# A change to a kernel

A Trainium2 kernel in raw Bass. Each change is traced through the code before it is run; then its result is given, and at the end why.

## The inputs

From the reference program:

~~~python
kernel_name = 'mk_vit_tower_cls_d1_tok_img1024_r4_804c13'
~~~

The reference program's inputs, by name, type and shape:

~~~text
x: float32 [32, 256, 64, 2]
cls_tok: float32 [1, 1, 256]
L0_tok_log_dt: float32 [256]
L0_tok_inv_A_real: float32 [256, 64]
L0_tok_A_imag: float32 [256, 64]
L0_tok_B_ri: float32 [256, 64, 2]
L0_attn_ln_w: float32 [256]
L0_attn_ln_b: float32 [256]
L0_attn_Wq: float32 [256, 1024]
L0_attn_Wkv: float32 [256, 2048]
L0_attn_q_gamma: float32 [16, 1, 64]
L0_attn_k_gamma: float32 [16, 1, 64]
L0_attn_Wo: float32 [1024, 256]
L0_ffn_Win: float32 [256, 64]
L0_ffn_bin_: float32 [64]
L0_ffn_W1: float32 [64, 16]
L0_ffn_b1: float32 [64, 16]
L0_ffn_W2: float32 [64, 16]
L0_ffn_b2: float32 [64]
L0_ffn_Wout: float32 [64, 256]
L0_ffn_bout: float32 [256]
~~~

## The kernel

This version passes the check below. Parts that the changes do not touch are left out, as marked.

~~~python
from contextlib import ExitStack
import concourse.bass as bass
from concourse import mybir
F32 = mybir.dt.float32
F16 = mybir.dt.float16
I32 = mybir.dt.int32
RMAX = bass.bass_isa.ReduceOp.max
ALU = mybir.AluOpType
ACT = mybir.ActivationFunctionType
AX = mybir.AxisListType
BATCHES = 32
P = 128
SEQ = 256
DIM = 256
NST = 64
HEADS, DH = 16, 64
INNER = HEADS * DH
TT = SEQ // P
LC = DIM // P
PAIRS = INNER // P
GROUPS = 4
M, MI = 64, 16
LN_EPS = 1e-5
RMS_EPS = 1e-8
HALVES = 4
STEP = DIM // HALVES
NC = 32
CHUNK = 16
QC, KC, VC, UC = 0, INNER, 2 * INNER, 3 * INNER
WCOLS = 3 * INNER + 2 * HEADS
class At:
    def __init__(self, add, reg=None, mul=0):
        self.add, self.reg, self.mul = add, reg, mul
    def __add__(self, n):
        return At(self.add + n, self.reg, self.mul)
    @property
    def parity(self):
        return self.add % 2
    @property
    def half(self):
        return At(self.add // 2, self.reg, self.mul // 2)
    def times(self, k):
        return self.add * k if self.reg is None else self.reg * (self.mul * k) + self.add * k
def wait(eng, sem, b, per, n):
    const = b.add * per + n
    if b.reg is None:
        if const > 0:
            eng.wait_ge(sem, const)
    else:
        assert const > 0
        eng.wait_ge(sem, b.reg * (b.mul * per) + const)
class Steps:
    def __init__(self, eng, sem, per):
        self.eng, self.sem, self.per, self.b, self.n = eng, sem, per, At(0), 0
    def begin(self, b):
        self.b, self.n = b, 0
    def did(self, ins):
        self.n += 1
        ins.then_inc(self.sem, 1)
    def settle(self):
        wait(self.eng, self.sem, self.b, self.per, self.n)
    def end(self):
        assert self.n == self.per, (self.n, self.per)
def token_program(nc, psum, ident, x, log_dt, inv_a, a_imag, b_ri, tokens):
    chunks = P // CHUNK
    ctx = ExitStack()
    with ctx:
        def sb(name, shape):
            return ctx.enter_context(nc.sbuf_tensor(name, shape, F32))
        def sem(name):
            return ctx.enter_context(nc.semaphore(name))
# ... lines 72 to 114 left out
        def _(sp):
# ... lines 116 to 127 left out
            with sp.Fori(0, chunks) as k:
                for j in range(jobs):
                    sp.wait_ge(ko_ready, k * jobs + (j + 1))
                    g, half = j // 2, j % 2
                    for a in range(HALVES):
                        dst = tokens[:, bass.ds(k * CHUNK + (g * P + half * 8), 8), a * STEP:(a + 1) * STEP]
# ... lines 134 to 157 left out
        def _(pe):
# ... lines 159 to 170 left out
            def product(k):
                par = k.parity
                wait(pe, cp_ready, k, 1, 1)
                wait(pe, qp_ready, k, 1, 1)
                for j in range(jobs):
                    g, half = j // 2, j % 2
# ... lines 177 to 191 left out
        def _(dve):
# ... lines 193 to 252 left out
            def stationary(k):
                par = k.parity
# ... lines 255 to 277 left out
        def _(pool):
# ... lines 279 to 282 left out
            for par in range(2):
                pool.memset(qp[par][:, 0, :, 0:1], 1.0).then_inc(pool_step, 1)
                pool.memset(qp[par][:, 1, :, 0:1], 0.0).then_inc(pool_step, 1)
            pool.wait_ge(pool_step, 5)
            pool.wait_ge(powers_ready, 1)
            first, per = 5, 2 + 5 * 6 - 1
            def moving(k):
# ... lines 290 to 295 left out
                wait(pool, pool_step, k, per, first + n)
                for i in range(1, 6):
# ... lines 298 to 303 left out
                    wait(pool, pool_step, k, per, first + n + 2)
                    pool.tensor_tensor(q[:, 0, :, m:2 * m], u[0], u[1], ALU.subtract).then_inc(pool_step, 1)
                    wait(pool, pool_step, k, per, first + n + 3)
                    pool.tensor_tensor(u[0], s[0], d[1], ALU.mult).then_inc(pool_step, 1)
                    pool.tensor_tensor(u[1], s[1], d[0], ALU.mult).then_inc(pool_step, 1)
                    wait(pool, pool_step, k, per, first + n + 5)
                    last = pool.tensor_tensor(q[:, 1, :, m:2 * m], u[0], u[1], ALU.add)
                    if i < 5:
                        last.then_inc(pool_step, 1)
                        wait(pool, pool_step, k, per, first + n + 6)
# ... lines 314 to 323 left out
class Weights:
    def __init__(self, nc, ctx):
        def sb(name, shape, dtype=F32):
            return ctx.enter_context(nc.sbuf_tensor(name, shape, dtype))
# ... lines 328 to 332 left out
        self.wo = sb("wo", [P, PAIRS, DIM])
# ... lines 334 to 348 left out
        self.half = sb("half", [P, 2 * HEADS])
def class_program(nc, psum, ident, wt, cls_tok, ln_w, ln_b, wq, wkv, q_gamma, k_gamma, wo,
                  w_in, b_in, w1, b1, w2, b2, w_out, b_out):
    ctx = ExitStack()
    with ctx:
        def sb(name, shape):
            return ctx.enter_context(nc.sbuf_tensor(name, shape, F32))
        def sem(name):
            return ctx.enter_context(nc.semaphore(name))
        stats = sb("c_stats", [P, 6])
        mv = sb("c_mv", [P, 2])
        rstd = sb("c_rstd", [P, 1])
        xn = sb("c_xn", [P, DIM])
# ... lines 362 to 373 left out
        var_ready = sem("c_var_ready")
        rstd_ready = sem("c_rstd_ready")
# ... lines 376 to 388 left out
        def _(sp):
            n = 0
            def load(dst, src):
                nonlocal n
                n += 1
                sp.dma_start(dst, src).then_inc(loaded, 16)
# ... lines 395 to 414 left out
        def _(pool):
            pool.memset(wt.half[:, :], -0.5).then_inc(pool_step, 1)
# ... lines 417 to 419 left out
            pool.wait_ge(var_ready, 1)
            pool.tensor_tensor(rstd[:, :], mv[:, 1:2], wt.half[:, 0:1], ALU.pow).then_inc(rstd_ready, 1)
            pool.wait_ge(ss_ready, 1)
            pool.tensor_tensor(rr[:, :, :].rearrange("p a h -> p (a h)"),
                               ss[:, :, :].rearrange("p a h -> p (a h)"), wt.half[:, :], ALU.pow).then_inc(rr_ready, 1)
        @block.tensor
        def _(pe):
# ... lines 427 to 437 left out
            for src, bank in ((wt.v_cls, (0, 7)), (tmp, (1, 2))):
                for c in range(PAIRS):
                    nc.tensor.transpose(psum[bank[c // 4]][:, (c % 4) * P:(c % 4 + 1) * P],
                                        src[:, c * P:(c + 1) * P], ident[:, :]).then_inc(pe_step, 1)
# ... lines 442 to 449 left out
        def _(dve):
# ... lines 451 to 455 left out
            tt, ts = nc.vector.tensor_tensor, nc.vector.tensor_scalar
# ... lines 457 to 467 left out
            ts(mv[:, 1:2], mv[:, 1:2], 1.0 + LN_EPS, LN_EPS * LN_EPS, ALU.mult, ALU.add).then_inc(var_ready, 1)
# ... lines 469 to 484 left out
            dve.wait_ge(rstd_ready, 1)
            link(ts(xn[:, :], wt.cls[:, :], mv[:, 0:1], rstd[:, 0:1], ALU.subtract, ALU.mult))
            link(tt(xn[:, :], xn[:, :], wt.ln_w[:, :], ALU.mult))
            tt(xn[:, :], xn[:, :], wt.ln_b[:, :], ALU.add).then_inc(xn_ready, 1)
# ... lines 489 to 497 left out
            ts(ss[:, :, :], ss[:, :, :], 1.0 / DH, RMS_EPS, ALU.mult, ALU.add).then_inc(ss_ready, 1)
# ... lines 499 to 502 left out
            ts(tmp[:, :], tmp[:, :], float(DH), None, ALU.mult).then_inc(rows_ready, 1)
# ... lines 504 to 519 left out
            dve.wait_ge(pe_step, LC + 6 + 2 * PAIRS)
# ... lines 521 to 533 left out
            dve.wait_ge(pe_step, LC + 6 + 2 * PAIRS + 1)
            link(nc.vector.tensor_copy(wt.scc[:, :], psum[3][0:HEADS, 0:1]))
            dve.wait_ge(pe_step, LC + 6 + 2 * PAIRS + 2)
            link(nc.vector.tensor_copy(wt.z[:, :], psum[4][0:HEADS, 0:DIM]))
# ... lines 538 to 551 stand in the diff
    HIGH_PARTS += 2 if _n[0] == "k" else 1
    HIGH_COUNT[_n] = HIGH_PARTS
PARTS = ((0, 0), (0, 1), (1, 0))
# ... lines 555 to 562 stand in the diff
        self.engine = {name: e for name, _, e in table}
        self.at = {name: i for i, (name, _, _) in enumerate(table)}
        self.count = {e: sum(x[2] == e for x in table) for e in ("act", "dve")}
    def in_slot(self, slot, engine=None):
        return [n for n, s, e in self.table if s == slot and (engine is None or e == engine)]
    def bank(self, name):
        return self.banks[self.at[name] % len(self.banks)]
    def wait_ready(self, eng, b, name):
        wait(eng, self.ready, b, len(self.table), self.at[name] + 1)
    def wait_copied(self, eng, b, name):
        i = self.at[name]
        e = self.table[i][2]
        wait(eng, self.freed[e], b, self.count[e], sum(x[2] == e for x in self.table[:i + 1]))
    def wait_bank(self, eng, b, name):
        i = self.at[name] - len(self.banks)
        if len(self.table) % len(self.banks) and i < 0:
            for j in range(len(self.table) - len(self.banks), len(self.table)):
                self.wait_copied(eng, b + -1, self.table[j][0])
            return
        if i < 0:
            self.wait_copied(eng, b + -1, self.table[i][0])
        else:
            self.wait_copied(eng, b, self.table[i][0])
def image_program(nc, psum, ident, ident16, wt, tokens, xb, pcc, out):
    ctx = ExitStack()
    with ctx:
        def sb(name, shape, dtype=F32):
            return ctx.enter_context(nc.sbuf_tensor("i_" + name, shape, dtype))
        def two(name, shape, dtype=F32):
            return [sb(f"{name}{i}", shape, dtype) for i in range(2)]
        def sem(name):
            return ctx.enter_context(nc.semaphore(name))
        x = two("x", [P, TT, DIM])
        carrier = sb("carrier", [P, 1])
        bn = sb("bn", [P, TT, 6])
        mv = sb("mv", [P, TT, 2])
        rstd = sb("rstd", [P, TT])
        xn = two("xn", [P, TT, DIM])
        xnt = sb("xnt", [P, LC, SEQ])
        xnt16 = sb("xnt16", [P, 2, LC, SEQ], F16)
        qs = sb("qs", [P, TT, INNER])
        ks = sb("ks", [P, TT, INNER])
        sq = two("sq", [P, 512])
# ... lines 606 to 612 left out
        lc = sb("lc", [P, TT, HEADS])
# ... lines 614 to 627 left out
        e16 = [sb(f"e16_{i}", [P, 2, TT, SEQ], F16) for i in range(PART_BUFS)]
# ... lines 629 to 636 left out
        ot = sb("ot", [P, PAIRS, SEQ])
        pclst = sb("pclst", [HEADS, SEQ])
# ... lines 639 to 645 left out
        relu = [sb(f"relu{i}", [P, P]) for i in range(4)]
        g = sb("g", [P, P])
        y = two("y", [P, TT, DIM])
# ... lines 649 to 655 stand in the diff
                 "group_step",]
        s = {n: sem("i_" + n) for n in names}
        x_loaded, stored = ([sem(f"i_{n}{p}") for p in range(2)] for n in ("x_loaded", "stored"))
        front = Jobs(FRONT, [psum[5], psum[6]], s["front_ready"],
                     {"act": s["front_copied_act"], "dve": s["front_copied_dve"]})
# ... lines 661 to 684 stand in the diff
                backwork(At(BATCHES - 1), slot)
        block = ctx.enter_context(nc.Block())
        @block.sync
        def _(sp):
            def load(b):
                wait(sp, s["xr_copied"], b, 1, -1)
                sp.dma_start(x[b.parity][:, :, :],
                             tokens[bass.ds(b.times(1), 1), :, :].rearrange("b (t p) l -> p (b t) l", p=P)
                             ).then_inc(x_loaded[b.parity], 16)
            def store(b):
                back.wait_copied(sp, b, "y")
                sp.dma_start(out[bass.ds(b.times(1), 1), 1:, :].rearrange("b (t p) l -> p (b t) l", p=P),
                             y[b.parity][:, :, :]).then_inc(stored[b.parity], 16)
# ... lines 698 to 705 left out
            load(At(BATCHES - 1))
            for b in range(BATCHES - 4, BATCHES):
                store(At(b))
            for p in range(2):
                sp.wait_ge(stored[p], 16 * (BATCHES // 2))
        @block.gpsimd
        def _(pool):
# ... lines 713 to 772 stand in the diff
                hi, lo = (e16[h % PART_BUFS][:, i, :, :].rearrange("p t k -> p (t k)") for i in range(2))
# ... lines 774 to 780 stand in the diff
            def scores(b, h):
                par, pair, rows = b.parity, h // 2, slice((h % 2) * DH, (h % 2 + 1) * DH)
                if h == 0:
                    front.wait_copied(pe, b, "qt3")
                    front.wait_copied(pe, b, "kt3")
                wait(pe, s["exp_done"], b, 2 * HEADS, 2 * (h - 1))
# ... lines 787 to 790 left out
                last.then_inc(s["scores_ready"], 1)
            def transpose_probs(b, h):
                wait(pe, s["elo_ready"], b, HEADS, h + 1)
# ... lines 794 to 800 left out
                last.then_inc(s["pt_ready"], 1)
# ... lines 802 to 811 left out
            def attention(b, slot, last=False):
# ... lines 813 to 820 left out
            def front_job(b, name):
                par, bank = b.parity, front.bank(name)
                front.wait_bank(pe, b, name)
# ... lines 824 to 829 left out
                elif name[0] in "kqv" and name[1] in "01":
                    half, t = int(name[1]), int(name[2])
                    col = {"q": QC, "k": KC, "v": VC}[name[0]] + half * 512
                    if name == "k00":
                        front.wait_copied(pe, b, "xt")
# ... lines 835 to 842 left out
                elif name[:2] in ("kt", "qt"):
                    j = int(name[2])
                    if name[0] == "k":
                        wait(pe, s["kn_ready"], b, 4, 2 * (j // 2) + 2)
                        src = ks
                    else:
                        front.wait_copied(pe, b, f"q{j // 2}1")
                        src = qs
# ... lines 851 to 859 left out
                elif name == "pc":
                    wait(pe, s["cp_ready"], b, 1, 1)
                    for t in range(TT):
                        last = mm(bank[:, t * HEADS:(t + 1) * HEADS], cp[:, t * P:(t + 1) * P],
                                  ident[0:HEADS, 0:HEADS], start=True, stop=True)
                elif name == "xb":
                    front.wait_copied(pe, b, "pc")
                    for c in range(LC):
                        for t in range(TT):
# ... lines 869 to 874 stand in the diff
                if name[:2] == "ot":
                    j = int(name[2])
                    wait(pe, s["o_copied"], b, GROUPS, j + 1)
                    for pr in range(2):
                        for t in range(TT):
                            lo = (2 * j + pr) * P
                            last = tr(bank[:, (pr * TT + t) * P:(pr * TT + t + 1) * P], o[:, t, lo:lo + P],
                                      ident[:, :])
                elif name == "pt":
# ... lines 884 to 896 stand in the diff
                        for t in range(TT):
                            last = tr(bank[:, (c * TT + t) * P:(c * TT + t + 1) * P], h1[:, t, c * P:(c + 1) * P],
                                      ident[:, :])
                elif name == "s":
                    for c in range(LC):
                        last = mm(bank[:, 0:SEQ], wt.w_in[:, c, :], yt[:, c, :], start=(c == 0), stop=(c == LC - 1))
                elif name == "y":
                    wait(pe, s["gate_summed"], b, MI + 1, MI + 1)
                    for t in range(TT):
                        last = mm(bank[:, t * DIM:(t + 1) * DIM], g[:, :], wt.w_out[:, t, :],
                                  start=True, stop=True)
# ... lines 908 to 914 stand in the diff
            def attention(b, slot, last=False):
                h = slot
                if h % 4 == 0 and not (b.reg is None and b.add == 0 and h == 0):
                    pb, q = (b, h // 4 - 1) if h else (b + -1, GROUPS - 1)
                    wait(act, s["arg_ready"], pb, GROUPS, q + 1)
                    cols = slice(4 * q, 4 * q + 4)
                    run(ecls[:, :, cols], earg[:, :, cols], ACT.Exp).then_inc(s["ecls_ready"], 1)
                if last:
                    return
                wait(act, s["nbias_ready"], b, 2 * HEADS, 2 * h + 2)
                wait(act, s["elo_ready"], b, HEADS, h + 1 - EXP_BUFS)
                for t in range(TT):
# ... lines 927 to 932 stand in the diff
                    front.wait_ready(act, b, name)
                    if name[0] == "v":
                        half, t = int(name[1]), int(name[2])
                        run(v[par][:, 0, t, half * 512:half * 512 + 512], bank[:, :], ACT.Copy).then_inc(s["xhi_ready"], 1)
                    elif name[0] == "q":
                        j = int(name[2])
                        run(qt[par][:, 0, 2 * j:2 * j + 2, :].rearrange("p c t -> p (c t)"), bank[:, :],
                            ACT.Copy).then_inc(s["xhi_ready"], 1)
                    else:
                        for pr in range(2):
                            c = 2 * int(name[2]) + pr
                            run(kt[par][:, 0, c, :], bank[:, pr * SEQ:(pr + 1) * SEQ], ACT.Copy,
                                scale=wt.gam[:, c:c + 1]).then_inc(s["xhi_ready"], 1)
                    return
                front.wait_ready(act, b, name)
# ... lines 948 to 953 stand in the diff
                    ins = run(ce[:, :], bank[0:HEADS, 0:SEQ], ACT.Exp, bias=ncm[:, 0:1], accum_out=cs[:, 0:1])
                ins.then_inc(s["front_copied_act"], 1)
                if name == "lc":
                    run(cse[:, :], wt.scc[:, :], ACT.Exp, bias=ncm[:, 0:1]).then_inc(s["cse_ready"], 1)
            def back_job(b, name):
                bank = back.bank(name)
                back.wait_ready(act, b, name)
                if name == "s":
                    for t in range(TT):
                        rows = slice(t * M, (t + 1) * M)
                        ins = run(st[rows, :], bank[rows, t * P:(t + 1) * P], ACT.Identity, bias=wt.b_in[rows, 0:1])
                        if t == 0:
                            ins.then_inc(s["relu_ready"], 1)
                else:
                    j = int(name[2])
                    ins = run(ot[:, 2 * j:2 * j + 2, :].rearrange("p c t -> p (c t)"), bank[:, :], ACT.Copy)
                ins.then_inc(s["back_copied_act"], 1)
# ... lines 971 to 981 stand in the diff
            images(act, attention,
                   lambda b, slot: [front_job(b, n) for n in front.in_slot(slot)
                                    if front.engine[n] == "act" or n in SPLIT], back_work)
        @block.vector
        def _(dve):
# ... lines 987 to 992 stand in the diff
                    step.did(nc.vector.bn_stats(stats[:, t, :], src[:, t, :]))
                step.settle()
                step.did(nc.vector.memset(carrier[:, :], 0.0))
                for t in range(TT):
                    step.did(nc.vector.bn_aggr(mean_var[:, t, :], stats[:, t, :]))
                step.settle()
                return mean_var[:, :, 1]
            def max_and_bias(b, h):
                wait(dve, s["scores_ready"], b, HEADS, h + 1)
                for t in range(TT):
                    wait(dve, s["nbias_ready"], b, 2 * HEADS, 2 * h + t - 1)
                    ts(scaled[t][:, :], psum[h % 2][:, t * SEQ:(t + 1) * SEQ], nrq[:, t, h:h + 1],
                       nru[:, t, h:h + 1], ALU.mult, ALU.min,
                       accum_out=nb[:, t, h:h + 1]).then_inc(s["nbias_ready"], 1)
                if h % 4 == 3:
# ... lines 1008 to 1017 stand in the diff
                nc.vector.tensor_copy(pt[h % 2][:, :, :, :].rearrange("p i k q -> p (i k q)"),
                                      psum[2 + h % 2][:, :].bitcast(F16)).then_inc(s["pt_copied"], 1)
# ... lines 1020 to 1030 left out
            def attention(b, slot, last=False):
                started = b.reg is not None or b.add > 0
                if slot == 0 and not last:
                    at.begin(b)
                    wait(dve, s["rq_ready"], b, 1, 1)
                    wait(dve, s["arg_ready"], b, GROUPS, 0)
                    at.did(ts(nrq[:, :, :], rq[b.parity][:, :, :], -1.0, None, ALU.mult))
                    at.settle()
                    at.did(tt(nru[:, :, :], nrq[:, :, :], u[b.parity][:, :, HEADS:], ALU.mult))
                    at.settle()
                    at.did(ts(nrq[:, :, :], nrq[:, :, :], wt.unscale[:, 0:1], None, ALU.mult))
                    at.settle()
# ... lines 1043 to 1054 stand in the diff
                elif slot % 4 == (AV_LAG - 1) % 4 and slot > AV_LAG and not last:
                    output_group(b, (slot - AV_LAG - 3) // 4)
                if slot == 7 and not last:
                    back.wait_copied(dve, b + -1, "wo")
                    nc.vector.tensor_copy(xr[:, :, :], x[b.parity][:, :, :]).then_inc(s["xr_copied"], 1)
            def front_job(b, name):
                par, bank = b.parity, front.bank(name)
                front.wait_ready(dve, b, name)
# ... lines 1063 to 1073 left out
                elif name in SPLIT:
                    wait(dve, s["xhi_ready"], b, HIGH_PARTS, HIGH_COUNT[name])
                    if name[0] == "v":
                        half, t = int(name[1]), int(name[2])
# ... lines 1078 to 1083 left out
                    else:
                        for pr in range(2):
                            c = 2 * int(name[2]) + pr
                            ins = nc.vector.scalar_tensor_tensor(kt[par][:, 1, c, :], bank[:, pr * SEQ:(pr + 1) * SEQ],
                                                                 wt.gam[:, c:c + 1], kt[par][:, 0, c, :],
                                                                 ALU.mult, ALU.subtract)
                            if pr == 0:
                                fs.did(ins)
                elif name == "pc":
                    ins = nc.vector.tensor_copy(cpt[:, :, :].rearrange("p t h -> p (t h)"), bank[:, 0:TT * HEADS])
                else:
# ... lines 1095 to 1114 stand in the diff
                                            AX.X, ALU.add).then_inc(s["square_summed"], 1)
                    if n % 4 == 3:
# ... lines 1117 to 1132 stand in the diff
                    fs.did(nc.vector.reciprocal(cinv[:, :], csum[:, :]))
                    fs.settle()
                    fs.did(tt(pcc[:, bass.ds(b.times(1), 1)], cse[:, :], cinv[:, :], ALU.mult))
                    ts(cp[:, :], ce[:, :], cinv[:, 0:1], None, ALU.mult).then_inc(s["cp_ready"], 1)
                for n in front.in_slot(slot, "dve"):
                    front_job(b, n)
                if slot == 15:
                    fs.end()
            def back_work(b, slot):
                if slot == 0:
                    bs.begin(b)
# ... lines 1144 to 1150 stand in the diff
                       xr[:, :, :].rearrange("p t l -> p (t l)"), ALU.add).then_inc(s["back_copied_dve"], 1)
# ... lines 1152 to 1169 stand in the diff
                            ins = ts(g[:, :], relu[0][:, :], wt.w2[:, 0:1], wt.b2[:, 0:1], ALU.mult, ALU.add)
                        else:
                            ins = nc.vector.scalar_tensor_tensor(g[:, :], relu[i % 4][:, :], wt.w2[:, i:i + 1], g[:, :],
                                                                 ALU.mult, ALU.add)
                        ins.then_inc(s["gate_summed"], 1)
                if slot == 15:
                    back.wait_ready(dve, b, "y")
                    wait(dve, s["hb_ready"], b, 1, 1)
                    yv = y[b.parity]
# ... lines 1179 to 1186 stand in the diff
    with ctx:
        def sb(name, shape):
            return ctx.enter_context(nc.sbuf_tensor("r_" + name, shape, F32))
        def sem(name):
            return ctx.enter_context(nc.semaphore("r_" + name))
        pc = sb("pc", [B, HEADS])
        up = sb("up", [B, 1])
        oc = sb("oc", [B, INNER])
        ot = sb("ot", [P, PAIRS, B])
        h1 = sb("h1", [B, DIM])
        bn = sb("bn", [B, 6])
        mv = sb("mv", [B, 2])
        rstd = sb("rstd", [B, 1])
# ... lines 1200 to 1206 left out
        oc_ready, ot_ready, var_ready, rstd_ready = sem("oc_ready"), sem("ot_ready"), sem("var_ready"), sem("rstd_ready")
        z_ready, zt_ready, g_ready, y_ready, stored = (sem(n) for n in ("z_ready", "zt_ready", "g_ready", "y_ready", "stored"))
# ... lines 1209 to 1215 left out
        def _(pool):
            pool.wait_ge(var_ready, 1)
            pool.tensor_tensor(rstd[:, :], mv[:, 1:2], wt.half[0:B, 0:1], ALU.pow).then_inc(rstd_ready, 1)
        @block.tensor
        def _(pe):
            mm, tr = nc.tensor.matmul, nc.tensor.transpose
# ... lines 1222 to 1236 left out
            pe.wait_ge(z_ready, 1)
# ... lines 1238 to 1245 left out
            mm(psum[7][0:B, 0:DIM], g[:, :], wt.w_out[0:M, 0, :], start=True, stop=True).then_inc(pe_step, 1)
# ... lines 1247 to 1255 left out
        def _(dve):
# ... lines 1257 to 1261 left out
            tt, ts = nc.vector.tensor_tensor, nc.vector.tensor_scalar
# ... lines 1263 to 1270 left out
            ts(oc[:, :], oc[:, :], up[:, 0:1], None, ALU.mult).then_inc(oc_ready, 1)
            dve.wait_ge(pe_step, 3)
            nc.vector.tensor_copy(ot[:, :, :].rearrange("p c b -> p (c b)"), psum[3][:, 0:PAIRS * B]).then_inc(ot_ready, 1)
# ... lines 1274 to 1277 left out
            ts(mv[:, 1:2], mv[:, 1:2], LN_EPS, None, ALU.add).then_inc(var_ready, 1)
            dve.wait_ge(rstd_ready, 1)
            ts(z[:, :], h1[:, :], mv[:, 0:1], rstd[:, 0:1], ALU.subtract, ALU.mult).then_inc(z_ready, 1)
# ... lines 1281 to 1293 left out
            tt(y[:, :], psum[7][0:B, 0:DIM], h1[:, :], ALU.add).then_inc(y_ready, 1)
def tower(nc, x, cls_tok, log_dt, inv_a, a_imag, b_ri, ln_w, ln_b, wq, wkv, q_gamma, k_gamma, wo,
          w_in, b_in, w1, b1, w2, b2, w_out, b_out, out):
    tokens = nc.dram_tensor("tokens", (NC, SEQ, DIM), F32, kind="Internal").ap()
    ctx = ExitStack()
    with ctx:
        psum = [ctx.enter_context(nc.psum_tensor(f"bank{i}", [P, 512], F32)) for i in range(8)]
# ... lines 1301 to 1317 left out
        wt = Weights(nc, ctx)
# ... lines 1319 to 1321 left out
        xb = ctx.enter_context(nc.sbuf_tensor("xb", [P, BATCHES, LC * HEADS], F32))
# ... lines 1323 to 1343 left out
~~~

## The check

Each version is built for the chip and then run in the instruction-level simulator with its race detector on. The run must end, and the outputs must be finite and agree with the reference within bounds. A version can fail by a data race, a semaphore race, a deadlock, NaN or inf, wrong values, a read of memory that it has not written, or a refusal by the build. The simulator fills memory that was never written with NaN and refuses most reads of bytes that still belong to an earlier tile.

## Change 1, to the kernel above

~~~diff
--- before.py
+++ after.py
@@ -538,14 +538,24 @@
             link(ts(wt.wo[:, :, :], wt.wo[:, :, :], wt.unscale[:, 1:2], None, ALU.mult))
             link(ts(wt.gam[:, :], wt.gam[:, :], wt.unscale[:, 1:2], None, ALU.mult))
 LOADS = 9 + 2 * 7
-FRONT = [("xt", 3, "dve"),
-         ("k00", 3, "act"), ("k01", 4, "act"), ("k10", 5, "act"), ("k11", 6, "act"), ("u", 6, "dve"),
-         ("q00", 7, "act"), ("q01", 8, "act"), ("q10", 9, "act"), ("q11", 10, "act"),
-         ("lc", 11, "act"), ("v00", 11, "dve"), ("kt0", 11, "dve"),
-         ("v01", 12, "dve"), ("kt1", 12, "dve"),
-         ("v10", 13, "dve"), ("kt2", 13, "dve"), ("qt0", 13, "dve"), ("pc", 13, "dve"),
-         ("v11", 14, "dve"), ("kt3", 14, "dve"), ("qt1", 14, "dve"),
-         ("qt2", 15, "dve"), ("qt3", 15, "dve"), ("xb", 15, "dve")]
+FRONT = [("xt", 0, "dve"),
+         ("k00", 1, "act"), ("k01", 1, "act"), ("k10", 2, "act"), ("k11", 2, "act"),
+         ("u", 3, "dve"), ("q00", 3, "act"),
+         ("lc", 6, "act"),
+         ("q01", 7, "act"), ("kt0", 7, "dve"), ("kt1", 7, "dve"),
+         ("q10", 8, "act"), ("kt2", 8, "dve"), ("kt3", 8, "dve"),
+         ("pc", 9, "dve"), ("q11", 9, "act"), ("qt0", 9, "dve"),
+         ("v00", 10, "dve"), ("qt1", 10, "dve"),
+         ("v01", 11, "dve"), ("qt2", 11, "dve"),
+         ("v10", 12, "dve"), ("qt3", 12, "dve"),
+         ("v11", 13, "dve"), ("xb", 14, "dve")]
+SUM_SLOTS = (2, 2, 3, 3, 4, 8, 9, 10)
+RK_SLOT, RQ_SLOT = 4, 11
+SCALE_SLOTS = (5, 6)
+LC_SLOT = 6
+PRE_SLOT = 11
+WO_SLOTS = (4, 5, 6)
+GATE_SLOT = 11
 SPLIT = [n for n, _, _ in FRONT if n[0] == "v" or n[:2] in ("kt", "qt")]
 HIGH_COUNT, HIGH_PARTS = {}, 0
 for _n in SPLIT:
@@ -555,8 +565,7 @@
 EXP_BUFS, PART_BUFS = 2, 4
 PT_LAG, AV_LAG = 2, 3
 BACK = [("ot0", 0, "act"), ("ot1", 1, "act"), ("ot2", 2, "act"), ("ot3", 3, "act"), ("pt", 3, "dve"),
-        ("wo", 4, "dve"), ("z2t", 8, "dve"), ("s", 9, "act"), ("y", 15, "dve")]
-OT3_SLOT = 3
+        ("wo", 6, "dve"), ("z2t", 9, "dve"), ("s", 10, "act"), ("y", 15, "dve")]
 class Jobs:
     def __init__(self, table, banks, ready, freed):
         self.table, self.banks, self.ready, self.freed = table, banks, ready, freed
@@ -649,7 +658,7 @@
         names = ["var_ready", "rstd_ready", "z_ready", "xn_ready", "front_ready",
                  "front_copied_act", "front_copied_dve", "square_ready", "square_summed", "mean_ready", "rk_ready",
                  "rq_ready", "kn_ready", "lc_ready", "cmax_ready", "cse_ready", "cp_ready",
-                 "pool_front_step", "front_step", "scores_ready", "nbias_ready", "exp_done", "ehi_ready", "elo_ready", "xhi_ready", "arg_ready",
+                 "pool_front_step", "front_step", "pre_step", "scores_ready", "nbias_ready", "exp_done", "ehi_ready", "elo_ready", "xhi_ready", "arg_ready",
                  "ecls_ready", "pt_ready", "pt_copied", "av_done", "o_copied", "attn_step", "pcls_ready",
                  "back_ready", "back_copied_act", "back_copied_dve", "var2_ready", "rstd2_ready",
                  "z2_ready", "hb_ready", "xr_copied", "relu_ready", "gate_summed", "back_step",
@@ -661,24 +670,31 @@
         back = Jobs(BACK, [psum[7]], s["back_ready"],
                     {"act": s["back_copied_act"], "dve": s["back_copied_dve"]})
         heads = lambda ap: ap.rearrange("p (h d) -> p h d", d=DH)
-        def images(eng, attention, frontwork, backwork):
-            def slots(b, with_front=True, with_back=True):
+        def images(eng, attention, frontwork, backwork, prework=lambda b, slot: None):
+            def slots(b, with_pre=True, with_front=True, with_back=True):
                 for slot in range(HEADS):
                     attention(b, slot)
                     if with_back:
                         backwork(b + -1, slot)
                     if with_front:
                         frontwork(b + 1, slot)
+                    if with_pre:
+                        prework(b + 2, slot)
+            for slot in range(HEADS):
+                prework(At(0), slot)
             for slot in range(HEADS):
                 frontwork(At(0), slot)
+                prework(At(1), slot)
             slots(At(0), with_back=False)
             slots(At(1))
             slots(At(2))
-            if BATCHES > 4:
-                with eng.Fori(0, BATCHES // 2 - 2) as i:
+            if BATCHES > 6:
+                with eng.Fori(0, BATCHES // 2 - 3) as i:
                     slots(At(3, i, 2))
                     slots(At(4, i, 2))
-            slots(At(BATCHES - 1), with_front=False)
+            slots(At(BATCHES - 3))
+            slots(At(BATCHES - 2), with_pre=False)
+            slots(At(BATCHES - 1), with_pre=False, with_front=False)
             for slot in range(HEADS):
                 if slot < AV_LAG:
                     attention(At(BATCHES), slot, last=True)
@@ -713,60 +729,49 @@
             step = Steps(pool, s["pool_front_step"], 12)
             def half_power(dst, src, ready):
                 pool.tensor_tensor(dst, src, wt.half[:, 0:dst.shape[1]], ALU.pow).then_inc(ready, 1)
-            def square(b, n, src):
-                wait(pool, s["square_summed"], b, 8, n - 1)
-                pool.tensor_tensor(sq[n % 2][:, :], src, src, ALU.mult).then_inc(s["square_ready"], 1)
             def scale_keys(b, half, t):
                 cols = slice(half * 512, half * 512 + 512)
                 kv = heads(ks[:, t, cols])
                 pool.tensor_tensor(kv, kv, rk[:, t, half * 8:half * 8 + 8].unsqueeze(2).to_broadcast([P, 8, DH]),
                                    ALU.mult).then_inc(s["kn_ready"], 1)
-            def front_work(b, slot):
-                if slot == 0:
+            def pre_work(b, slot):
+                if slot == PRE_SLOT:
                     step.begin(b)
                     wait(pool, s["var_ready"], b, 1, 1)
                     half_power(rstd[:, :], mv[:, :, 1], s["rstd_ready"])
-                if slot == 1:
+                if slot == PRE_SLOT + 2:
                     wait(pool, s["z_ready"], b, TT, TT)
                     wn, bnn = (t[:, :].unsqueeze(1).to_broadcast([P, TT, DIM]) for t in (wt.ln_w, wt.ln_b))
                     xv = xn[b.parity][:, :, :]
                     step.did(pool.tensor_tensor(xv, xv, wn, ALU.mult))
                     step.settle()
                     pool.tensor_tensor(xv, xv, bnn, ALU.add).then_inc(s["xn_ready"], 1)
-                for n, name in enumerate(("k00", "k01", "k10", "k11")):
-                    if slot == 4 + n:
-                        front.wait_copied(pool, b, name)
-                        square(b, n, ks[:, n % 2, n // 2 * 512:n // 2 * 512 + 512])
-                if slot == 8:
+            def front_work(b, slot):
+                if slot == RK_SLOT:
                     wait(pool, s["mean_ready"], b, 2, 1)
                     half_power(rk[:, :, :].rearrange("p t h -> p (t h)"),
                                ss[:, 0, :, :].rearrange("p t h -> p (t h)"), s["rk_ready"])
-                for n, name in enumerate(("q00", "q01", "q10", "q11")):
-                    if slot == 9 + n:
-                        front.wait_copied(pool, b, name)
-                        square(b, 4 + n, qs[:, n % 2, n // 2 * 512:n // 2 * 512 + 512])
-                if slot in (9, 10):
-                    if slot == 9:
+                if slot in SCALE_SLOTS:
+                    if slot == SCALE_SLOTS[0]:
+                        front.wait_copied(pool, b, "k11")
                         wait(pool, s["rk_ready"], b, 1, 1)
                     for t in range(TT):
-                        scale_keys(b, slot - 9, t)
-                if slot == 13:
+                        scale_keys(b, slot - SCALE_SLOTS[0], t)
+                if slot == RQ_SLOT:
                     wait(pool, s["mean_ready"], b, 2, 2)
                     half_power(rq[b.parity][:, :, :].rearrange("p t h -> p (t h)"),
                                ss[:, 1, :, :].rearrange("p t h -> p (t h)"), s["rq_ready"])
             def back_work(b, slot):
-                if slot == 5:
+                if slot == 7:
                     wait(pool, s["var2_ready"], b, 1, 1)
                     half_power(rstd2[:, :], mv2[:, :, 1], s["rstd2_ready"])
-                if slot == 6:
+                if slot == 7:
                     wait(pool, stored[b.parity], b.half, 16, 0)
                     pool.tensor_tensor(y[b.parity][:, :, :], h1[:, :, :], wt.b_out[:, :].unsqueeze(1).to_broadcast([P, TT, DIM]),
                                        ALU.add).then_inc(s["hb_ready"], 1)
             def attention(b, slot, last=False):
-                if slot == 0 and (b.reg is not None or b.add > 0):
-                    low_probs(b + -1, HEADS - 1)
-                elif slot > 0 and not last:
-                    low_probs(b, slot - 1)
+                if not last:
+                    low_probs(b, slot)
             def low_probs(b, h):
                 wait(pool, s["ehi_ready"], b, HEADS, h + 1)
                 wait(pool, s["pt_ready"], b, HEADS, h + 1 - PART_BUFS)
@@ -774,7 +779,7 @@
                 pool.tensor_tensor(lo, e[h % EXP_BUFS][:, :, :].rearrange("p t k -> p (t k)"), hi,
                                    ALU.subtract).then_inc(s["elo_ready"], 1)
             step.per = 1
-            images(pool, attention, front_work, back_work)
+            images(pool, attention, front_work, back_work, pre_work)
         @block.tensor
         def _(pe):
             mm, tr = nc.tensor.matmul, nc.tensor.transpose
@@ -869,6 +874,27 @@
                             last = mm(bank[:, c * HEADS:(c + 1) * HEADS], xn[par][:, t, c * P:(c + 1) * P],
                                       cpt[:, t, :], start=(t == 0), stop=(t == TT - 1))
                 last.then_inc(s["front_ready"], 1)
+            def project_output(b, part):
+                bank = back.bank("wo")
+                if part == 0:
+                    back.wait_bank(pe, b, "wo")
+                    back.wait_copied(pe, b, "ot3")
+                products = [(t, c) for t in range(TT) for c in range(PAIRS + 1)]
+                size = len(products) // len(WO_SLOTS)
+                for t, c in products[part * size:(part + 1) * size]:
+                    dst = bank[:, t * DIM:(t + 1) * DIM]
+                    if c < PAIRS:
+                        mm(dst, ot[:, c, t * P:(t + 1) * P], wt.wo[:, c, :], start=(c == 0), stop=False)
+                    else:
+                        last = mm(dst, pclst[:, t * P:(t + 1) * P], wt.z[:, :], start=False, stop=True)
+                if part == len(WO_SLOTS) - 1:
+                    last.then_inc(s["back_ready"], 1)
+            def back_work(b, slot):
+                if slot in WO_SLOTS:
+                    project_output(b, WO_SLOTS.index(slot))
+                for n in back.in_slot(slot):
+                    if n != "wo":
+                        back_job(b, n)
             def back_job(b, name):
                 bank = back.bank(name)
                 back.wait_bank(pe, b, name)
@@ -884,13 +910,6 @@
                     wait(pe, s["pcls_ready"], b, 1, 1)
                     for t in range(TT):
                         last = tr(bank[0:HEADS, t * P:(t + 1) * P], pcls[:, t, :], ident[:, :])
-                elif name == "wo":
-                    back.wait_copied(pe, b, "ot3")
-                    for t in range(TT):
-                        dst = bank[:, t * DIM:(t + 1) * DIM]
-                        for c in range(PAIRS):
-                            mm(dst, ot[:, c, t * P:(t + 1) * P], wt.wo[:, c, :], start=(c == 0), stop=False)
-                        last = mm(dst, pclst[:, t * P:(t + 1) * P], wt.z[:, :], start=False, stop=True)
                 elif name == "z2t":
                     wait(pe, s["z2_ready"], b, 1, 1)
                     for c in range(LC):
@@ -908,7 +927,7 @@
                 last.then_inc(s["back_ready"], 1)
             images(pe, attention,
                    lambda b, slot: [front_job(b, n) for n in front.in_slot(slot)],
-                   lambda b, slot: [back_job(b, n) for n in back.in_slot(slot)])
+                   back_work)
         @block.scalar
         def _(act):
             run = nc.scalar.activation
@@ -927,6 +946,9 @@
                     run(e[h % EXP_BUFS][:, t, :], psum[h % 2][:, t * SEQ:(t + 1) * SEQ], ACT.Exp,
                         scale=rq[b.parity][:, t, h:h + 1], bias=nb[:, t, h:h + 1],
                         accum_out=esum[:, t, h:h + 1]).then_inc(s["exp_done"], 1)
+                wait(act, s["pt_ready"], b, HEADS, h + 1 - PART_BUFS)
+                wait(act, s["exp_done"], b, 2 * HEADS, 2 * (h + 1))
+                run(e16[h % PART_BUFS][:, 0, :, :], e[h % EXP_BUFS][:, :, :], ACT.Copy).then_inc(s["ehi_ready"], 1)
             def front_job(b, name):
                 par, bank = b.parity, front.bank(name)
                 if name[0] == "v" or name[:2] in ("qt", "kt"):
@@ -948,6 +970,9 @@
                 if name[0] in "kqv" and name[1] in "01":
                     half, t = int(name[1]), int(name[2])
                     dst = {"q": qs, "k": ks}[name[0]]
+                    n = 4 * (name[0] == "q") + 2 * half + t
+                    wait(act, s["square_summed"], b, 8, n - 1)
+                    run(sq[n % 2][:, :], bank[:, :], ACT.Square).then_inc(s["square_ready"], 1)
                     ins = run(dst[:, t, half * 512:half * 512 + 512], bank[:, :], ACT.Copy)
                 else:
                     wait(act, s["cmax_ready"], b, 1, 1)
@@ -971,11 +996,11 @@
             def back_work(b, slot):
                 for n in back.in_slot(slot, "act"):
                     back_job(b, n)
-                if 10 <= slot < 14:
-                    if slot == 10:
+                if GATE_SLOT <= slot < GATE_SLOT + 4:
+                    if slot == GATE_SLOT:
                         back.wait_copied(act, b, "s")
                         wait(act, s["relu_ready"], b, MI + 1, 1)
-                    for i in range(4 * (slot - 10), 4 * (slot - 10) + 4):
+                    for i in range(4 * (slot - GATE_SLOT), 4 * (slot - GATE_SLOT) + 4):
                         wait(act, s["gate_summed"], b, MI + 1, i - 2)
                         run(relu[i % 4][:, :], st[:, :], ACT.Relu, scale=wt.w1[:, i:i + 1],
                             bias=wt.b1[:, i:i + 1]).then_inc(s["relu_ready"], 1)
@@ -987,6 +1012,7 @@
             tt, ts = nc.vector.tensor_tensor, nc.vector.tensor_scalar
             fs = Steps(dve, s["front_step"], 13)
             bs = Steps(dve, s["back_step"], 4)
+            ps = Steps(dve, s["pre_step"], 5)
             at = Steps(dve, s["attn_step"], 40)
             def normalise_stats(src, stats, mean_var, step):
                 for t in range(TT):
@@ -1008,10 +1034,6 @@
                     cols = slice(h - 3, h + 1)
                     wait(dve, s["nbias_ready"], b, 2 * HEADS, 2 * h + 2)
                     tt(earg[:, :, cols], nb[:, :, cols], nru[:, :, cols], ALU.subtract).then_inc(s["arg_ready"], 1)
-            def high_probs(b, h):
-                wait(dve, s["exp_done"], b, 2 * HEADS, 2 * (h + 1))
-                wait(dve, s["pt_ready"], b, HEADS, h + 1 - PART_BUFS)
-                nc.vector.tensor_copy(e16[h % PART_BUFS][:, 0, :, :], e[h % EXP_BUFS][:, :, :]).then_inc(s["ehi_ready"], 1)
             def copy_probs(b, h):
                 wait(dve, s["pt_ready"], b, HEADS, h + 1)
                 wait(dve, s["av_done"], b, HEADS, h - 1)
@@ -1043,12 +1065,11 @@
                     at.did(ts(rq[b.parity][:, :, :], nrq[:, :, :], -1.0, None, ALU.mult))
                 if not last:
                     max_and_bias(b, slot)
-                for work, lag in ((high_probs, 1), (copy_probs, PT_LAG)):
-                    if slot >= lag:
-                        if not last:
-                            work(b, slot - lag)
-                    elif started:
-                        work(b + -1, HEADS + slot - lag)
+                if slot >= PT_LAG:
+                    if not last:
+                        copy_probs(b, slot - PT_LAG)
+                elif started:
+                    copy_probs(b + -1, HEADS + slot - PT_LAG)
                 if slot == AV_LAG - 1 and started:
                     output_group(b + -1, GROUPS - 1)
                     tt(pcls[:, :, :], ecls[:, :, :], rinv[:, :, :], ALU.mult).then_inc(s["pcls_ready"], 1)
@@ -1095,20 +1116,24 @@
                     ins = nc.vector.tensor_copy(xb[:, bass.ds(b.times(1), 1), :].rearrange("p b n -> p (b n)"),
                                                 bank[:, 0:LC * HEADS])
                 ins.then_inc(s["front_copied_dve"], 1)
+            def pre_work(b, slot):
+                par = b.parity
+                if slot == PRE_SLOT:
+                    ps.begin(b)
+                    wait(dve, x_loaded[par], b.half, 16, 16)
+                    var = normalise_stats(x[par], bn, mv, ps)
+                    ts(var, var, 1.0 + LN_EPS, LN_EPS * LN_EPS, ALU.mult, ALU.add).then_inc(s["var_ready"], 1)
+                    ps.end()
+                if slot == PRE_SLOT + 1:
+                    wait(dve, s["rstd_ready"], b, 1, 1)
+                    for t in range(TT):
+                        ts(xn[par][:, t, :], x[par][:, t, :], mv[:, t, 0:1], rstd[:, t:t + 1],
+                           ALU.subtract, ALU.mult).then_inc(s["z_ready"], 1)
             def front_work(b, slot):
                 par = b.parity
                 if slot == 0:
                     fs.begin(b)
-                    wait(dve, x_loaded[par], b.half, 16, 16)
-                    var = normalise_stats(x[par], bn, mv, fs)
-                    ts(var, var, 1.0 + LN_EPS, LN_EPS * LN_EPS, ALU.mult, ALU.add).then_inc(s["var_ready"], 1)
-                if slot == 1:
-                    wait(dve, s["rstd_ready"], b, 1, 1)
-                    for t in range(TT):
-                        ts(xn[par][:, t, :], x[par][:, t, :], mv[:, t, 0:1], rstd[:, t:t + 1],
-                           ALU.subtract, ALU.mult).then_inc(s["z_ready"], 1)
-                if 5 <= slot < 9 or 10 <= slot < 14:
-                    n = slot - 5 if slot < 9 else slot - 6
+                for n in (n for n in range(8) if SUM_SLOTS[n] == slot):
                     which, half, t = n // 4, n % 4 // 2, n % 2
                     wait(dve, s["square_ready"], b, 8, n + 1)
                     nc.vector.tensor_reduce(ss[:, which, t, half * 8:half * 8 + 8], heads(sq[n % 2][:, :]),
@@ -1117,16 +1142,15 @@
                         wait(dve, s["square_summed"], b, 8, n + 1)
                         f = ss[:, which, :, :]
                         ts(f, f, wt.rms_scale[:, which:which + 1], RMS_EPS, ALU.mult, ALU.add).then_inc(s["mean_ready"], 1)
-                if slot == 10:
+                if slot == LC_SLOT:
                     wait(dve, s["rk_ready"], b, 1, 1)
                     front.wait_copied(dve, b, "u")
                     tt(lc[:, :, :], rk[:, :, :], u[par][:, :, 0:HEADS], ALU.mult).then_inc(s["lc_ready"], 1)
-                if slot == 11:
                     front.wait_ready(dve, b, "lc")
                     fs.did(nc.vector.tensor_reduce(cm[:, :], front.bank("lc")[0:HEADS, 0:SEQ], AX.X, ALU.max))
                     fs.settle()
                     ts(ncm[:, :], cm[:, :], wt.scc[:, 0:1], -1.0, ALU.max, ALU.mult).then_inc(s["cmax_ready"], 1)
-                if slot == 12:
+                if slot == LC_SLOT + 1:
                     wait(dve, s["cse_ready"], b, 1, 1)
                     fs.did(tt(csum[:, :], cs[:, :], cse[:, :], ALU.add))
                     fs.settle()
@@ -1144,7 +1168,7 @@
                 if slot == 3:
                     back.wait_ready(dve, b, "pt")
                     nc.vector.tensor_copy(pclst[:, :], psum[7][0:HEADS, 0:SEQ]).then_inc(s["back_copied_dve"], 1)
-                if slot == 4:
+                if slot == 6:
                     back.wait_ready(dve, b, "wo")
                     wait(dve, s["xr_copied"], b, 1, 1)
                     tt(h1[:, :, :].rearrange("p t l -> p (t l)"), psum[7][:, :],
@@ -1152,18 +1176,18 @@
                     back.wait_copied(dve, b, "wo")
                     var = normalise_stats(h1, bn2, mv2, bs)
                     ts(var, var, LN_EPS, None, ALU.add).then_inc(s["var2_ready"], 1)
-                if slot == 7:
+                if slot == 8:
                     wait(dve, s["rstd2_ready"], b, 1, 1)
                     wait(dve, s["hb_ready"], b, 1, 1)
                     for t in range(TT):
                         ts(h1[:, t, :], h1[:, t, :], mv2[:, t, 0:1], rstd2[:, t:t + 1],
                            ALU.subtract, ALU.mult).then_inc(s["gate_summed" if t == 0 else "z2_ready"], 1)
-                if slot == 8:
+                if slot == 9:
                     back.wait_ready(dve, b, "z2t")
                     nc.vector.tensor_copy(yt[:, :, :].rearrange("p c t -> p (c t)"),
                                           psum[7][:, :]).then_inc(s["back_copied_dve"], 1)
-                if 10 <= slot < 14:
-                    for i in range(4 * (slot - 10), 4 * (slot - 10) + 4):
+                if GATE_SLOT <= slot < GATE_SLOT + 4:
+                    for i in range(4 * (slot - GATE_SLOT), 4 * (slot - GATE_SLOT) + 4):
                         wait(dve, s["relu_ready"], b, MI + 1, i + 2)
                         wait(dve, s["gate_summed"], b, MI + 1, i + 1)
                         if i == 0:
@@ -1179,8 +1203,8 @@
                     tt(yv[:, :, :].rearrange("p t l -> p (t l)"), psum[7][:, :],
                        yv[:, :, :].rearrange("p t l -> p (t l)"), ALU.add).then_inc(s["back_copied_dve"], 1)
                     bs.end()
-            fs.per, bs.per, at.per = 15, 5, 4
-            images(dve, attention, front_work, back_work)
+            fs.per, bs.per, at.per, ps.per = 10, 5, 4, 5
+            images(dve, attention, front_work, back_work, pre_work)
 def class_rows_program(nc, psum, ident, wt, xb, pcc, out):
     B = BATCHES
     ctx = ExitStack()
~~~

### Trace

1. Hunks in order.
- FRONT is re-slotted (25 jobs), with constants SUM_SLOTS to GATE_SLOT added.
- BACK moves `wo` to 6, `z2t` to 9 and `s` to 10.
- A semaphore `pre_step` is added.
- `images` gains `prework(b + 2)`, and the loop is shortened.
- Pool loses the squares. Its normalisation moves to `pre_work`, and `low_probs` runs in the same slot.
- PE splits `wo` into three parts on psum[7].
- ACT gains Square into `sq` and the fp16 copy into `e16`.
- DVE loses `high_probs`, moves the layer norm to `pre_work` and re-slots its sums, lc and back work. Step sizes change.

2. Image coverage. With BATCHES 32, `Fori(0, 13)` runs images 3 to 28, and 29, 30 and 31 follow. Prework runs 0, then 1 beside front 0, then b+2 from slots(0) to slots(29), ending at 31. Front 31 runs in slots(30). Nothing is missed or doubled.

3. Step counts. `normalise_stats` does 2 + 1 + 2 = 5. `fs.per` goes from 15 to 10 and `ps.per` is 5; both agree. In the loop `At(3,i,2) + 2` is At(5,i,2) with half At(2,i,1), so every waited constant is positive.

4. Is x loaded in time? DVE at slot 11 of slots(b) waits `x_loaded[par], b.half, 16, 16` for image b+2. `load(b+2)` waits for b+1 counts of `xr_copied`, that is xr(b), copied at slot 7 of slots(b). That precedes slot 11 on DVE. SP must not hold the load behind store(b-1), since that y is produced at slot 15. The SP loop (lines 698 to 705) is left out. The printed tail issues `load(At(BATCHES - 1))` before store(28), which is the needed order; nothing printed shows the other one.

5. xn hazards. xn[b parity] is rewritten at slot 12 of slots(b). Its last reader for image b is PE's `xb` at slot 14 of slots(b-1), whose `front_ready` DVE awaited there. Pool then scales at slot 13 after `z_ready`, and PE's xt is at slot 0 of slots(b+1). mv and rstd: DVE waits `rstd_ready` at slot 12 before any later overwrite, and Pool writes the next rstd only after a later `var_ready`. Ordered.

6. FRONT banks. Index parity gives psum[5] and psum[6]; job i waits for the copy of i-2. 25 is odd, so jobs 0 and 1 wait for both jobs 23 and 24 of the previous image. By hand: slot 7 has q01 (8), kt0 (9), kt1 (10); q01 waits q00, kt0 waits lc, kt1 waits q01. Slot 9 has pc (14), q11 (15), qt0 (16), waiting for kt2, kt3 and pc. Each producer sits in the same or an earlier slot, and PE, ACT and DVE all follow table order, so the counts match.

7. Squares: can they deadlock? ACT waits `square_summed, b, 8, n - 1`.
- n=2 (slot 2) needs 1 sum, done at DVE slot 2, which needs only the slot 1 square.
- n=3 needs 2, same slot.
- n=4 (slot 3) needs 3, DVE slot 3, using k10 from slot 2.
- n=5 (slot 7) needs 4; n=6 (slot 8) needs 5, from slot 4.
- n=7 (slot 9) needs 6, and n=5 is summed at slot 8.

At n=0 of the next image 8b-1 covers sq[0]'s last use, n=6. No cycle. Square reads the bank before the Copy that raises `front_copied_act`; ScalarE is strict FIFO, so PE's reuse follows both. The operands are a [P, 512] PSUM input and a [P, 512] SBUF output, which are legal.

8. Key and class chain. `mean_ready` comes at DVE slot 3 (n=3). Pool makes rk at slot 4 and scales keys at 5 and 6 after `k11` copied. kt0 and kt1 at slot 7 need kn 2; kt2 and kt3 at slot 8 need 4. lc: DVE slot 6 waits rk and u (slot 3), and PE's lc is in slot 6 behind the last `wo` part, which DVE consumed earlier in that slot. ACT waits `cmax_ready`, so its read of the bank follows DVE's. cp comes at DVE slot 7 and pc at slot 9. qt0 and qt1 wait q01 and qt2 waits q11 at slot 9. ss half 1 is rewritten at slot 4 after DVE awaited `rq_ready` at attention slot 0.

9. Probabilities on ACT. For head h, exp waits elo(h-2), so e[h%2] is free. The e16 copy waits `exp_done` 2(h+1) and pt_ready h-3, the transpose of head h-4, issued by PE about slot h-2. Pool's `low_probs(b, h)` waits ehi in the same slot, and PE's transpose two slots later waits elo. In the tail, DVE still runs copy_probs for heads 14 and 15 in last slots 0 and 1; nothing is left for Pool.

10. Does dropping v11 behind qt3 expose v? `scores` now covers only qt3, which used to imply v11. DVE copies v11 at slot 13 of slots(b-1), before `max_and_bias(b, 0)` in its order. nbias leads to exp, ehi, elo, transpose and pt_copied, all before the AV product. Thus PE's read is ordered by that chain even for image 31, which has no later front job. Writing v[par] at slot 10 comes after AV of b-1, finished by slot 2 and seen by ACT through ot3 at slot 3.

11. `wo` split. There are 18 products in parts of 6: t0 c0..5; t0 c6..8 with t1 c0..2; t1 c3..8. Bank 7 belongs to `back` alone, and pt and ot3 are awaited in part 0. The start of t1 clears has_written bits over the bank, as the Trainium skill's PSUM page says, but t0's group is finished by then and its data stay. `last` is assigned at t1 c8 in part 2 before its increment; `wo` is skipped in the other list.

12. Back chain. DVE slot 6 writes h1, and xr for the next image is copied at slot 7 after the `wo` wait. Pool slot 7 makes rstd2, then reads h1 for y. DVE slot 8 waits both `rstd2_ready` and `hb_ready`. PE z2t is slot 9, s slot 10 (after z2t copied), gates 11 to 14, y 15. `stored` for y two images back was issued earlier by SP. In order.

13. kt, qt and u hazards. kt[par] is written at slot 7 of slots(b), where image b-1's scores are done. ks and qs are rewritten after kt3 and qt were awaited by ACT through `front_ready`. u[par] is rewritten at slot 3, after lc and attention slot 0 of its old image.

14. No step found a fault. The riskiest access is PE's read of v after the reordering, closed by the nbias to `elo_ready` to `pt_copied` chain. The remaining doubt is the unseen SP order of step 4. The forecast is that the version passes.

Verdict before the run: it passes the check (chance of passing: 84 in 100).

### Result

The version passed the check.

## Why change 1 passed

A near version failed with a data race:

~~~text
RaceCondition: Single-core race (core 0)
READ(i_ks) without proper synchronization with prior op WRITE(i_ks) which is Activation instruction #57, but this READ is only synchronized with Activation instructions through #56.
Prior Instruction I-8253 : ACT Activation out=[dt.float32@i_ks_set+1536:[[2048, 128], [1, 512]]] in=[dt.float32@bank5_set:[[512, 128], [1, 512]], 0, 1, 0] func=ActivationFunctionType.Copy  update:S[i_front_copied_act]++1
Current Instruction I-1680 :  PL TensorTensor out=[dt.float32@i_ks_set+1536:[[2048, 128], [1, 512]]] in=[dt.float32@i_ks_set+1536:[[2048, 128], [1, 512]], dt.float32@i_rk_set+24:[[32, 128], [1, 8], [0, 64]]] op=AluOpType.mult  update:S[i_kn_ready]++1
~~~

From that version to this one:

~~~diff
--- before.py
+++ after.py
@@ -754,4 +754,5 @@
                 if slot in SCALE_SLOTS:
                     if slot == SCALE_SLOTS[0]:
+                        front.wait_copied(pool, b, "k11")
                         wait(pool, s["rk_ready"], b, 1, 1)
                     for t in range(TT):
~~~

The easiest place to break is Pool's read of `ks` in `scale_keys`. In this change ACT squares the PSUM bank, `run(sq[n % 2][:, :], bank[:, :], ACT.Square).then_inc(s["square_ready"], 1)`, and only then copies the bank into `ks`, raising `front_copied_act`. The chain square_ready, square_summed, mean_ready, `rk_ready` therefore starts before that Copy. For k11 it orders Pool after the Square but not after the Copy behind it.

The near version lacks `front.wait_copied(pool, b, "k11")`. Its message names the pair: a TensorTensor READ of i_ks at +1536 (t=1, half 1, since 1024 + 512 = 1536, so k11) against Activation #57, a Copy, with ordering only through #56, likely k11's Square. Earlier k copies precede that Square in ACT's order, so the one wait suffices.

Before the change, `square` on Pool read `ks` itself after `front.wait_copied(pool, b, name)`, so Pool had already waited for every copy. The removed block took those waits away, and the added line replaces what was needed. The deciding rule, that an increment covers its own instruction and not a later one, shows in the code and in the message's "only synchronized with Activation instructions through #56". A chip run is not run.

The trace in hindsight. The forecast was right, but the trace passed over the deciding spot: step 8 says only "scales keys at 5 and 6 after `k11` copied". That is true, yet it never says that `rk_ready` starts at Squares issued ahead of the Copy, and step 14 names PE's read of v as riskiest instead.

Step 10 is false in "`scores` now covers only qt3": the code waits `qt3` and `kt3`.

The rest recounts correctly, 25 jobs, 18 products in parts of 6, and the seven square waits that step 7 lists (it leaves out n=1) included. Steps 4 and 12 rested on the left-out SP loop; step 9's "about slot h-2" and step 10's AV timing on left-out PE lines. The pass settles these doubts for the simulator.

To carry over. When a statistic moves to read the PSUM bank before the copy into SBUF, check that each reader of the SBUF copy waits for the copy itself, not only for a chain that starts at the statistic; list the waits that leave with a removed block.
